# A change to a kernel

A Trainium2 kernel in raw Bass. Each change is traced through the code before it is run; then its result is given, and at the end why.

## The inputs

From the reference program:

~~~python
kernel_name = 'mk_adaln_d1_jaxref_r8_d1f5a4'
~~~

The reference program's inputs, by name, type and shape:

~~~text
L0_attn_x: float32 [2, 1024, 256]
L0_attn_Wq: float32 [256, 2048]
L0_attn_bq: float32 [2048]
L0_attn_Wk: float32 [256, 512]
L0_attn_bk: float32 [512]
L0_attn_Wv: float32 [256, 512]
L0_attn_bv: float32 [512]
L0_attn_Wo: float32 [2048, 256]
L0_attn_bo: float32 [256]
L0_ffn_w_gate: float32 [256, 8]
L0_ffn_w1: float32 [8, 256, 512]
L0_ffn_w3: float32 [8, 256, 512]
L0_ffn_w2: float32 [8, 512, 256]
L0_c: float32 [2, 256]
L0_wmod: float32 [256, 1536]
~~~

## The kernel

This version passes the check below. Parts that the changes do not touch are left out, as marked.

~~~python
import math
from contextlib import ExitStack
import numpy as np
import concourse.bass as bass
from concourse import mybir
from concourse.alu_op_type import AluOpType as ALU
B, S, E = 2, 1024, 256
NQ, NKV, HD = 16, 4, 128
HG = NQ // NKV
WINDOW = 64
NX, TOPK, INNER = 8, 2, 512
SOFTCAP, EPS = 30.0, 1e-5
P = 128
EC = E // P
TILES = S // P
ALL = B * TILES
TOKENS = B * S
HALF = TILES // 2
W_SCALE = 64.0
P_SCALE = 64.0
K_SCALE = 1.0 / math.sqrt(HD)
MASKED = -1e30
REGION = TOKENS + P
ROWS = NX * REGION + P
UNUSED_ROW = NX * REGION
SLOTS = 40
ROW = 2 * E + 2
SKIP = TOPK * TOKENS
HALVES = ALL // HALF
PER_HALF = NKV * HALF
UNITS = HALVES * PER_HALF
FIRST_SLOT, LAST_SLOT = -11, (HALVES - 1) * PER_HALF + 33
Q_AHEAD = 6
def ring_entries():
    at = {}
    for i, pair in enumerate([[("ln", 0, 0), ("ln", 0, 1)]]
                             + [[("k", 0, 2 * i), ("k", 0, 2 * i + 1)] for i in range(2)]
                             + [[("v", 0, 2 * i), ("v", 0, 2 * i + 1)] for i in range(2)]
                             + [[("q", 2 * i, 0), ("q", 2 * i + 1, 0)] for i in range(3)]):
        at[i - 9 if i else -10] = pair
    for k in range(UNITS - Q_AHEAD):
        at[k] = [("q", k + Q_AHEAD, 0)]
    for H in range(1, HALVES):
        first = PER_HALF * H
        for kind, slots in (("ln", (-17, -16)), ("v", (-13, -12, -11, -10)), ("k", (-7, -5, -4, -3))):
            for j, d in enumerate(slots):
                at.setdefault(first + d, []).append((kind, H, j))
    for H in range(HALVES):
        for d, e in ((23, ("lt", H, 0)), (24, ("lt", H, 1)), (26, ("lg", H, 0)), (30, ("rk", H, 0))):
            at.setdefault(PER_HALF * H + d, []).append(e)
    return at
RING = ring_entries()
assert max(map(len, RING.values())) <= 2
ORDER = [e for k in sorted(RING) for e in RING[k]]
ENTRIES = len(ORDER)
NTH = {e: n for n, e in enumerate(ORDER)}
VAL_AT = {e: n for n, e in enumerate(e for e in ORDER if e[0] == "v")}
ROPED = [e for e in ORDER if e[0] in "qk"]
SPLIT = [e for e in ORDER if e[0] in ("q", "k", "ln")]
NSPLIT = len(SPLIT)
ON_POOL = [e for k in sorted(RING) for e in RING[k] if e[0] in "qk" and k >= 0 and (e[0] == "k" or len(RING[k]) == 1)]
ON_VECTOR = [e for e in ROPED if e not in ON_POOL]
NZ, NA = 3, 4
NORMS = sorted([(FIRST_SLOT, "in", 0)] + [(PER_HALF * H - (19 if H == 1 else 22), "in", H) for H in range(1, HALVES)]
               + [(PER_HALF * H + 20, "out", H) for H in range(HALVES)])
NORM_AT = {slot: n for n, (slot, _, _) in enumerate(NORMS)}
X_ORDER = [0, 1, 2, 3, 4, 5, 6, 8, 10, 11, 12, 7, 9] + list(range(13, 3 * NX))
SPLIT_X = {59: [0], 60: [1], 61: [2], 62: [3], 63: [4], 64: [5, 6], 65: [7, 8], 66: [9, 10], 68: [11],
           69: [12, 13, 14], 73: [15, 16, 17]}
LATE_X = 18
assert sorted(X_ORDER) == list(range(3 * NX)) and sum(SPLIT_X.values(), []) == list(range(LATE_X))
ROPE_IN = 16 * 5
SMALL_IN = 16 * 11
POOL_READY = 7
def layer_kernel(nc, x, wq, bq, wk, bk, wv, bv, wo, bo, w_gate, w1, w3, w2, c_t, wmod,
# ... lines 76 to 78 left out
    ACT = mybir.ActivationFunctionType
    X = mybir.AxisListType.X
    routed = nc.dram_tensor("routed", [ROWS, ROW], f16).ap()
    results = nc.dram_tensor("results", [TOPK * TOKENS, E], f32).ap()
    with ExitStack() as ctx:
        def sb(name, shape, dt):
            return ctx.enter_context(nc.sbuf_tensor(name, shape, dt))
        def sem(name):
            return ctx.enter_context(nc.semaphore(name))
        PER_X = 6 * 1024
        region = sb("region", [P, NX * PER_X], f16)
        taken = [0]
        def carve(cols):
            at = taken[0]
            taken[0] += cols
            assert taken[0] <= NX * PER_X
            return region[:, at:at + cols]
# ... lines 96 to 99 left out
        KEYS = WINDOW + S
# ... lines 101 to 131 left out
        gates = sb("gates", [P, 4, B, E], f32)
# ... lines 133 to 146 left out
        G = [P, HALF, NX]
# ... lines 148 to 170 left out
        NST = 8
        def xst(n):
            return (stage, xstage, arot_stage, q_stage)[n % NST // 2][:, n % 2, :]
# ... lines 174 to 179 left out
        after = exps[:, 0, :, :].rearrange("p j n -> p (j n)")[:, 0:SLOTS * NX].rearrange(
            "p (s x) -> p s x", x=NX)
# ... lines 182 to 188 left out
        PAIRS = ALL // 2
        pair = region[:, 0:PAIRS * TOPK * 2 * E * 2].bitcast(f32).rearrange(
            "p (a k t n) -> p a k t n", a=PAIRS, k=TOPK, t=2)
        def bank(name):
            return ctx.enter_context(nc.psum_tensor(name, [P, 512], f32))
        ring = [bank("ring0"), bank("ring1")]
        score = [bank("score0"), bank("score1")]
        t_ps = bank("t_ps")
        o_ps = bank("o_ps")
        y_ps = [bank("y0"), bank("y1")]
        wmod_s = q_flat[:, 0:6144].bitcast(f32).rearrange("p (c n) -> p c n", c=EC)
        wide_c = probs[:, :, :, :].rearrange("p a j n -> p (a j n)")[:, 0:EC * B * P].rearrange(
            "p (c b n) -> p c b n", c=EC, b=B)
# ... lines 202 to 210 left out
        s_wmod_in = sem("wmod_in")
# ... lines 212 to 217 left out
        s_wide_done = sem("wide_done")
        s_mod_cols = sem("mod_cols")
        s_mod_wide = sem("mod_wide")
        s_wide_taken = sem("wide_taken")
# ... lines 222 to 228 left out
        s_wo_lo = sem("wo_lo")
# ... lines 230 to 296 left out
        def slot_list():
            return range(FIRST_SLOT, LAST_SLOT + 1)
        def norm_in(H):
            return xn if H == 0 else stage[:, 0, :].rearrange("p (t n) -> p t n", t=HALF)
        def tail_at(k, d):
            return next((H for H in range(HALVES) if k == PER_HALF * H + d), None)
        SPLIT_AT = {e: n for n, e in enumerate(SPLIT)}
        ROPED_AT = {e: n for n, e in enumerate(ROPED)}
        def rotated(e):
            return (s_rotated_pool, ON_POOL.index(e) + 1) if e in ON_POOL else (s_rotated, ON_VECTOR.index(e) + 1)
        def bias_of(e):
            kind, i, j = e
            return (i % PER_HALF) // HALF * HG + i % HG if kind == "q" else NQ + j
        def dest(e, s):
            kind, i, j = e
            src = arot[:, SPLIT_AT[e] % NA, :]
            if kind == "q":
                return (q_s[:, i // 4 % 2, s, :, i % 4, :], src.rearrange("p (t q) -> p t q", q=64))
            if kind == "k":
                return keys[:, j, s, WINDOW + 512 * (i % 2):WINDOW + 512 * (i % 2 + 1)], src
            return hT[:, s, j, 512 * (i % 2):512 * (i % 2 + 1)], src
        @block.sync
        def _(sp):
# ... lines 320 to 322 left out
            wmod_v = wmod.rearrange("(c p) n -> p c n", p=P)
            sp.dma_start(wmod_s[:, :, 0:512], wmod_v[:, :, 0:512]).then_inc(s_cols_in, 16)
            sp.dma_start(ident_f[:, :], ident).then_inc(s_ident_in, 16)
            sp.dma_start(wk_f, wk.rearrange("(c p) n -> p c n", p=P)).then_inc(s_wkv_in[0], 16)
# ... lines 327 to 330 left out
            sp.dma_start(wq_f, wq.rearrange("(c p) n -> p c n", p=P)).then_inc(s_wq_in, 16)
            sp.dma_start(wmod_s[:, :, 512:1536], wmod_v[:, :, 512:1536]).then_inc(s_wmod_in, 16)
            for dst, src in ((masks[:, :, :].bitcast(u16), mask_t), (ident_h[:, :], ident16),
                             (ident_b[:, :].bitcast(u16), identb),
# ... lines 335 to 343 left out
            for i in range(4):
                if i >= 2:
                    sp.wait_ge(s_wo_lo, i - 1)
                sp.dma_start(stage[:, i % 2, :].rearrange("p (h n) -> p h n", h=4),
                             wo[4 * i * HD:4 * (i + 1) * HD, :].rearrange("(h p) n -> p h n", p=P)
# ... lines 349 to 377 left out
            for e in range(NX):
                row = nc.sync.value_load(counts_i[0:1, e:e + 1], min_val=0, max_val=ROWS - P)
                sp.dma_start(routed[bass.ds(row, P), :], pad[:, :]).then_inc(s_pads_written, 16)
            sp.wait_ge(s_routed_rows, HALVES * TOPK * HALF * 16)
            sp.wait_ge(s_pads_written, 16 * (NX + 1))
            sp.wait_ge(s_slots_ready, 1)
            sp.wait_ge(s_expert_lo, 3 * NX - 2)
            def load_slot(i, a, first):
                row = nc.sync.value_load(slot_ri[0:1, bass.ds(i * 4 + a, 1)] if not isinstance(i, int)
                                         else slot_ri[0:1, a:a + 1], min_val=0, max_val=ROWS - P)
                if not first:
                    sp.wait_ge(s_y_written[a % 2], (i * 2 + a // 2 - 1) * 16)
                sp.dma_start(x_rows[:, a, :], routed[bass.ds(row, P), :]).then_inc(s_slot_in[a], 16)
# ... lines 391 to 399 left out
            for n in range(PAIRS):
                for k in range(TOPK):
                    sp.dma_start(pair[:, n, k, :, :], res_v[:, k, 2 * n:2 * n + 2, :]).then_inc(s_pair_in[n], 16)
            for n in range(PAIRS):
                sp.wait_ge(s_summed_up, n + 1)
# ... lines 405 to 407 left out
        def _(pe):
            mm = nc.tensor.matmul
            def three(out_ap, lhs, rhs, first, last):
                mm(out_ap, lhs(0), rhs(0), start=first, stop=False)
                mm(out_ap, lhs(0), rhs(1), start=False, stop=False)
                return mm(out_ap, lhs(1), rhs(0), start=False, stop=last)
            pe.wait_ge(s_cols_in, 16)
            pe.wait_ge(s_silu_done, 1)
            for v in range(4):
                for c in range(EC):
                    last = mm(score[0][:, B * v:B * (v + 1)], wmod_s[:, c, v * P:(v + 1) * P], silu_c[:, c, :],
                              start=(c == 0), stop=(c == EC - 1))
            last.then_inc(s_mod_cols, 1)
            def modulation():
                pe.wait_ge(s_wmod_in, 16)
                pe.wait_ge(s_wide_done, 1)
                for bb in range(B):
                    for half in range(2):
                        for c in range(EC):
                            last = mm((t_ps, o_ps, y_ps[0], y_ps[1])[2 * bb + half][:, :], wide_c[:, c, bb, :],
                                      wmod_s[:, c, 512 * (half + 1):512 * (half + 2)],
                                      start=(c == 0), stop=(c == EC - 1))
                        last.then_inc(s_mod_wide, 1)
            def entry(e):
                kind, i, j = e
                n = NTH[e]
                bank = ring[n % 2]
                if n >= 2:
                    pe.wait_ge(s_ring_freed, n - 1)
                if kind == "ln":
                    if i == 0:
                        pe.wait_ge(s_ident_in, 16)
                    pe.wait_ge(s_normed, i + 1)
                    for t in range(HALF):
                        last = nc.tensor.transpose(bank[:, t * P:(t + 1) * P], norm_in(i)[:, t, j * P:(j + 1) * P],
                                                   ident_f[:, :])
                elif kind in "kq":
                    half = i if kind == "k" else i // PER_HALF
                    cols = slice(half % 2 * 512, (half % 2 + 1) * 512)
                    if kind == "k":
                        w, at = wk_s, j * HD
                        if e == ("k", 0, 0):
                            pe.wait_ge(s_wkv_lo, 1)
                    else:
                        w, at = wq_s, bias_of(e) * HD
                        if i == 0:
                            pe.wait_ge(s_wq_lo, 2 * EC)
                    pe.wait_ge(s_split_lo, SPLIT_AT[("ln", half, 1)] + 1)
                    for c in range(EC):
                        last = three(bank[:, :], lambda s: w[:, s, c, at:at + HD],
                                     lambda s: hT[:, s, c, cols], c == 0, c == EC - 1)
                elif kind == "v":
                    at = (i % 2 * HALF + j) * P
                    rows = slice(at, at + P)
                    if e == ("v", 0, 0):
                        pe.wait_ge(s_wkv_lo, 2)
                    pe.wait_ge(s_split_lo, SPLIT_AT[("ln", i, 1)] + 1)
                    for c in range(EC):
                        last = three(bank[:, :], lambda s: hT[:, s, c, rows], lambda s: wv_s[:, s, c, :],
                                     c == 0, c == EC - 1)
                elif kind == "lt":
                    pe.wait_ge(s_h2_done, i + 1)
                    for t in range(2):
                        for c in range(EC):
                            last = nc.tensor.transpose(bank[:, (2 * t + c) * P:(2 * t + c + 1) * P],
                                                       xn[:, 2 * j + t, c * P:(c + 1) * P], ident_f[:, :])
                elif kind == "lg":
                    pe.wait_ge(s_ring_freed, NTH[("lt", i, 1)] + 1)
                    for t in range(HALF):
                        for c in range(EC):
                            at = (2 * (t % 2) + c) * P
                            last = mm(bank[:, t * NX:(t + 1) * NX], h2T[:, t // 2, at:at + P], wg_s[:, c, :],
                                      start=(c == 0), stop=(c == EC - 1))
                else:
                    pe.wait_ge(s_shifted_s, i + 1)
                    width = (HALF + 1) * NX
                    mm(bank[:, 0:width], lower_h[:, :], chosen[:, :, :].rearrange("p t n -> p (t n)"),
                       start=True, stop=False)
                    for t in range(HALF):
                        m = HALF - t
                        last = mm(bank[:, (t + 1) * NX:width].rearrange("p (t n) -> p t n", n=NX), ones_h[:, :],
                                  chosen[:, t:t + 1, :].to_broadcast([P, m, NX]), start=False, stop=(m == 1))
                last.then_inc(s_ring_filled, 1)
            def where(k):
                h = k // PER_HALF
                return h, k // HALF % NKV, HALF * (h % 2) + k % HALF
            def scores(k):
                h, g, t = where(k)
                if k >= 2:
                    pe.wait_ge(s_exped, k - 1)
                if k == 0:
                    pe.wait_ge(s_small_in, SMALL_IN)
                    pe.wait_ge(s_pool_ready, POOL_READY)
                if k % 4 == 0:
                    need = max(SPLIT_AT[("q", k + 3, 0)], SPLIT_AT[("k", h, g)])
                    pe.wait_ge(s_split_lo, need + 1)
                bank = score[k % 2]
                mm(bank[:, :], ident_b[:, :], masks[:, 1 if t == 0 else 0, :], start=True, stop=False)
                for blk in range(2):
                    for hp in range(2):
                        cols = bank[:, (2 * blk + hp) * P:(2 * blk + hp + 1) * P]
                        def kk(s):
                            if blk:
                                at = WINDOW + t * P
                                return keys[:, g, s, at:at + P]
                            v = keys[:, g, s, 0:P]
                            return bass.AP(v.tensor, v.offset + WINDOW + t * P,
                                           [list(v.ap[0]), [-WINDOW, 2], [1, WINDOW]])
                        def qq(s):
                            return q_s[:, k // 4 % 2, s, 2 * (t % HALF) + blk, 2 * hp:2 * hp + 2, :].rearrange(
                                "p h q -> p (h q)")
                        mm(cols, qq(0), kk(0), start=False, stop=False)
                        mm(cols, qq(0), kk(1), start=False, stop=False)
                        last = mm(cols, qq(1), kk(0), start=False, stop=(blk == 1 and hp == 1))
                last.then_inc(s_scored, 1)
            def transposed(k):
                pe.wait_ge(s_normalized, k + 1)
                if k == 0:
                    pe.wait_ge(s_wide_taken, 4)
                if k >= 1:
                    pe.wait_ge(s_pT_lo, k)
                for j in range(4):
                    last = nc.tensor.transpose(t_ps[:, j * P:(j + 1) * P], probs[:, k % 2, j, :], ident_f[:, :])
                last.then_inc(s_probs_t, 1)
            def attend(k):
# ... lines 533 to 536 left out
                if k % PER_HALF == 0:
                    pe.wait_ge(s_vals_crossed[h % 2], (h // 2 + 1) * 64)
                o_v = o_ps[:, :].rearrange("p (h n) -> p h n", h=HG)
                for blk in range(2):
                    v = vals_of[blk]
# ... lines 542 to 546 left out
            def project(k):
                h, g, t = where(k)
                u = k % 4
                pe.wait_ge(s_att_lo, k + 1)
                if h >= 1 and g == 0 and u % 2 == 0:
                    pe.wait_ge(s_y_taken, 2 * h - 1 + u // 2)
                if k == 0:
                    pe.wait_ge(s_wo_lo, 4)
                cols = y_ps[u // 2][:, (u % 2) * E:(u % 2 + 1) * E]
                for n in range(HG):
                    for i, (sa, sw) in enumerate(((0, 0), (0, 1), (1, 0))):
                        last = mm(cols, att[:, k % 2, sa, n, :], wo_s[:, sw, g * HG + n, :],
                                  start=(g == 0 and n == 0 and i == 0 and u % 2 == 0),
                                  stop=(g == 3 and n == 3 and i == 2), skip_group_check=True)
                last.then_inc(s_projected, 1)
            for k in slot_list():
                if k == -5:
                    modulation()
                if 0 <= k < UNITS:
                    scores(k)
                for e in RING.get(k, ()):
                    entry(e)
                if 0 <= k - 1 < UNITS:
                    transposed(k - 1)
                if 0 <= k - 2 < UNITS:
                    attend(k - 2)
                if 0 <= k - 3 < UNITS:
                    project(k - 3)
            pe.wait_ge(s_expert_lo, 3 * NX)
            pe.wait_ge(s_slots_ready, 1)
            x_ps, it_ps, d_ps = ring[0], t_ps, o_ps
            x_ps_h = x_ps[:, :].bitcast(f16)
            def rows_t(s, i, a, first):
                pe.wait_ge(s_slot_in[a], (i + 1) * 16)
                if not first:
                    pe.wait_ge(s_xT_done, s)
                for q in range(4):
                    last = nc.tensor.transpose(x_ps_h[:, q * P:(q + 1) * P], x_rows[:, a, q * P:(q + 1) * P],
                                               ident_h[:, :])
                last.then_inc(s_xT_ps, 1)
            def up(s, a, early):
                e = nc.tensor.value_load(slot_xi[0:1, bass.ds(s, 1)] if not isinstance(s, int)
                                         else slot_xi[0:1, s:s + 1], min_val=0, max_val=NX - 1)
                pe.wait_ge(s_xT_done, s + 1)
                if not early:
                    pe.wait_ge(s_inner_done, s - 1)
                for w, (bank, done) in enumerate(((score[a % 2], s_up_ps), (y_ps[a % 2], s_gate_ps))):
                    for c in range(EC):
                        last = three(bank[:, :], lambda q: xT[:, a % 2, (2 * q + c) * P:(2 * q + c + 1) * P],
                                     lambda q: region[:, bass.ds(e * PER_X + ((2 * w + q) * EC + c) * INNER, INNER)],
                                     c == 0, c == EC - 1)
                    last.then_inc(done, 1)
            def inner_t(s, a, first):
                pe.wait_ge(s_inner_done, s + 1)
                if not first:
                    pe.wait_ge(s_innerT_lo, s)
                for q in range(4):
                    last = nc.tensor.transpose(it_ps[:, q * P:(q + 1) * P], inner[:, a % 2, q * P:(q + 1) * P],
                                               ident_f[:, :])
                last.then_inc(s_innerT_ps, 1)
            def down(s, a, first):
                e = nc.tensor.value_load(slot_xi[0:1, bass.ds(s, 1)] if not isinstance(s, int)
                                         else slot_xi[0:1, s:s + 1], min_val=0, max_val=NX - 1)
                pe.wait_ge(s_innerT_lo, s + 1)
                if not first:
                    pe.wait_ge(s_y_out, s)
                for c in range(INNER // P):
                    last = three(d_ps[:, 0:E], lambda q: innerT[:, a % 2, q, c * P:(c + 1) * P],
                                 lambda q: region[:, bass.ds(e * PER_X + 4 * 1024 + q * 1024 + c * E, E)],
                                 c == 0, c == INNER // P - 1)
                last.then_inc(s_down_ps, 1)
            def slot(i, a, head):
                s = i * 4 + a
                rows_t(s, i, a, head and a == 0)
                if not head or a >= 2:
                    down(s - 2, a - 2, head and a == 2)
                if not head or a >= 1:
                    inner_t(s - 1, a - 1, head and a == 1)
                up(s, a, head and a < 2)
# ... lines 626 to 634 left out
        def _(act):
            A = nc.scalar.activation
            act.wait_ge(s_c_in, 16)
            A(silu_c[:, :, :], c_s[:, :, :], ACT.Silu).then_inc(s_silu_done, 1)
            def split_wkv(i):
                act.wait_ge(s_wkv_in[i], 16)
                A((wk_s, wv_s)[i][:, 0], (wk_f, wv_f)[i], ACT.Copy, scale=(W_SCALE * K_SCALE, W_SCALE)[i]
                  ).then_inc(s_wkv_hi, 1)
            def split_wq(c):
                if c == 0:
                    act.wait_ge(s_wq_in, 16)
                for n in range(2):
                    A(wq_s[:, 0, c, n * 1024:(n + 1) * 1024], wq_f[:, c, n * 1024:(n + 1) * 1024],
                      ACT.Copy, scale=W_SCALE).then_inc(s_wq_hi, 1)
            def split_wo(i):
                act.wait_ge(s_wo_in[i % 2], 16 * (i // 2 + 1))
                A(wo_s[:, 0, 4 * i:4 * (i + 1), :], stage[:, i % 2, :].rearrange("p (h n) -> p h n", h=4),
                  ACT.Copy, scale=W_SCALE).then_inc(s_wo_hi, 1)
            split_wkv(0)
            split_wkv(1)
            act.wait_ge(s_scaled_bias, 1)
            def split_expert(n):
# ... lines 657 to 666 left out
                at = m // 3 * PER_X + m % 3 * 2048
                A(region[:, at:at + 1024], xst(n), ACT.Copy, scale=W_SCALE).then_inc(s_expert_hi, 1)
            def swap(e):
                r, n = ROPED_AT[e], NTH[e]
                act.wait_ge(s_ring_filled, n + 1)
                if r >= NZ:
                    before, value = rotated(ROPED[r - NZ])
                    act.wait_ge(before, value)
                col = bias_of(e)
                z = zrot[:, r % NZ, :]
                bank = ring[n % 2]
                A(z[0:64], bank[64:P, :], ACT.Identity, bias=bias_c[64:P, col:col + 1])
                A(z[64:P], bank[0:64, :], ACT.Identity, bias=bias_c[0:64, col:col + 1]).then_inc(s_swapped, 1)
            for k in slot_list():
                if 0 <= k - 2 < UNITS:
                    u = k - 2
                    act.wait_ge(s_probs_t, u + 1)
                    if u >= 2:
                        act.wait_ge(s_att_ps, u - 1)
                    A(pT[:, u % 2, 0, :], t_ps[:, :], ACT.Copy, scale=P_SCALE).then_inc(s_pT_hi, 1)
                if 0 <= k - 3 < UNITS:
                    u = k - 3
# ... lines 689 to 694 left out
                if 0 <= k < UNITS:
# ... lines 696 to 701 left out
                    last.then_inc(s_exped, 1)
                for e in RING.get(k, ()):
                    if e[0] in "qk":
                        swap(e)
                    elif e[0] == "v":
                        act.wait_ge(s_ring_filled, NTH[e] + 1)
                        if e[1] >= 2:
                            act.wait_ge(s_att_ps, PER_HALF * (e[1] - 1))
                            if e[1] % 2 == 0 and e[2] == 3:
                                act.wait_ge(s_att_ps, PER_HALF * (e[1] - 1) + 1)
                        A(vals[:, 0, e[1] % 2 * HALF + e[2], :], ring[NTH[e] % 2][:, :], ACT.Copy,
                          scale=1 / W_SCALE).then_inc(s_val_hi, 1)
                for e in RING.get(k - 1, ()):
                    if e in SPLIT_AT:
                        if e[0] == "ln":
                            act.wait_ge(s_ring_freed, NTH[e] + 1)
                        else:
                            turned_sum, value = rotated(e)
                            act.wait_ge(turned_sum, value)
                        if e[0] == "q" and e[1] >= 8:
                            act.wait_ge(s_scored, e[1] // 4 * 4 - 4)
                        if e[0] == "k" and e[1] >= 2:
                            last_use = (PER_HALF * (e[1] - 1) + HALF * e[2] if e[1] % 2 == 0
                                        else PER_HALF * (e[1] - 2) + HALF * e[2] + 3)
                            act.wait_ge(s_scored, last_use + 1)
                        dst, src = dest(e, 0)
                        A(dst, src, ACT.Copy).then_inc(s_split_hi, 1)
                if k in (-9, -8):
                    split_wq(k + 9)
                if -7 <= k < -3:
                    split_wo(k + 7)
                if k == -4:
                    for bb in range(B):
                        for v in range(2):
                            act.wait_ge(s_mod_wide, 2 * bb + v + 1)
                            A(gates[:, 2 * v:2 * v + 2, bb, :],
                              (t_ps, o_ps, y_ps[0], y_ps[1])[2 * bb + v][:, :].rearrange("p (v n) -> p v n", v=2),
                              ACT.Copy).then_inc(s_wide_taken, 1)
                h = tail_at(k, 23)
                if h is not None:
                    act.wait_ge(s_h2_done, h + 1)
                    if h:
                        act.wait_ge(s_routed_rows, h * 128)
                    A(pay[:, :, 0:E], xn[:, :, :], ACT.Copy).then_inc(s_pay_hi, 1)
                h = tail_at(k, 27)
                if h is not None:
                    act.wait_ge(s_ring_freed, NTH[("lg", h, 0)] + 1)
                    A(capped[:, :, :], logit[:, :, :], ACT.Tanh, scale=1 / SOFTCAP).then_inc(s_capped_s, 1)
                h = tail_at(k, 30)
                if h is not None:
# ... lines 752 to 757 left out
            def inner_hi(s, a, early):
                act.wait_ge(s_innerT_ps, s + 1)
                if not early:
                    act.wait_ge(s_down_ps, s - 1)
                A(innerT[:, a % 2, 0, :], t_ps[:, :], ACT.Copy).then_inc(s_innerT_hi, 1)
            def result(s, half, a, early):
                act.wait_ge(s_down_ps, s + 1)
                if not early:
                    act.wait_ge(s_y_written[a % 2], half * 16)
                A(y_s[:, a % 2, :], o_ps[:, 0:E], ACT.Copy, scale=1 / W_SCALE).then_inc(s_y_out, 1)
            def slot(i, a, head):
                s = i * 4 + a
                if not head or a >= 1:
                    inner_hi(s - 1, a - 1, head and a < 3)
                if not head or a >= 2:
                    result(s - 2, i * 2 + a // 2 - 1, a - 2, head)
                act.wait_ge(s_up_ps, s + 1)
                if not head or a >= 2:
                    act.wait_ge(s_inner_done, s - 1)
                A(silu_g[:, a % 2, :], score[a % 2][:, :], ACT.Silu, scale=1 / W_SCALE
                  ).then_inc(s_silu_g_done, 1)
# ... lines 779 to 793 left out
        def _(dve):
            V = nc.vector
            done = [0]
            def link(ins):
                done[0] += 1
                ins.then_inc(s_vector_step, 1)
                dve.wait_ge(s_vector_step, done[0])
            S_ = V.scalar_tensor_tensor
            dve.wait_ge(s_silu_done, 1)
            for c in range(EC):
                last = V.tensor_copy(wide_c[:, c], silu_c[:, c, :].unsqueeze(2).to_broadcast([P, B, P]))
            last.then_inc(s_wide_done, 1)
            def modulation_and_biases():
                dve.wait_ge(s_mod_cols, 1)
                V.tensor_copy(mod_c[:, 0:2, :], score[0][:, 0:4].rearrange("p (c b) -> p c b", b=B))
                V.tensor_scalar(mod_c[:, 2:4, :], score[0][:, 4:8].rearrange("p (c b) -> p c b", b=B), 1.0, None,
                                ALU.add)
                dve.wait_ge(s_rope_in, ROPE_IN)
                V.tensor_scalar(bias_c[:, 0:NQ], bias_c[:, 0:NQ], W_SCALE, None, ALU.mult)
                V.tensor_scalar(bias_c[:, NQ:NQ + NKV], bias_c[:, NQ:NQ + NKV], W_SCALE * K_SCALE, None, ALU.mult)
                V.tensor_scalar(bias_c[:, NQ + NKV:NQ + 2 * NKV], bias_c[:, NQ + NKV:NQ + 2 * NKV], P_SCALE,
                                None, ALU.mult).then_inc(s_scaled_bias, 1)
                dve.wait_ge(s_scaled_bias, 1)
            def split_wk():
                dve.wait_ge(s_wkv_hi, 1)
                S_(wk_s[:, 1], wk_f, W_SCALE * K_SCALE, wk_s[:, 0], ALU.mult, ALU.subtract).then_inc(s_wkv_lo, 1)
            def split_wv():
                dve.wait_ge(s_wkv_hi, 2)
                S_(wv_s[:, 1], wv_f, W_SCALE, wv_s[:, 0], ALU.mult, ALU.subtract).then_inc(s_wkv_lo, 1)
            def split_wq(c):
                for n in range(2):
                    dve.wait_ge(s_wq_hi, 2 * c + n + 1)
                    S_(wq_s[:, 1, c, n * 1024:(n + 1) * 1024], wq_f[:, c, n * 1024:(n + 1) * 1024], W_SCALE,
                       wq_s[:, 0, c, n * 1024:(n + 1) * 1024], ALU.mult, ALU.subtract).then_inc(s_wq_lo, 1)
            def split_wo(i):
                dve.wait_ge(s_wo_hi, i + 1)
                S_(wo_s[:, 1, 4 * i:4 * (i + 1), :], stage[:, i % 2, :].rearrange("p (h n) -> p h n", h=4), W_SCALE,
                   wo_s[:, 0, 4 * i:4 * (i + 1), :], ALU.mult, ALU.subtract).then_inc(s_wo_lo, 1)
            def form_gates(i):
                gv = gates_flat[:, (0, 3)[i // 4 % 2], :]
# ... lines 834 to 849 left out
            def split_expert(n):
                dve.wait_ge(s_expert_hi, n + 1)
                at = X_ORDER[n] // 3 * PER_X + X_ORDER[n] % 3 * 2048
                S_(region[:, at + 1024:at + 2048], xst(n), W_SCALE, region[:, at:at + 1024],
                   ALU.mult, ALU.subtract).then_inc(s_expert_lo, 1)
            def xt(t, n=1):
                return x_flat[:, t * E:(t + n) * E]
            def statistics(n):
                _, which, H = NORMS[n]
                if which == "in":
                    dve.wait_ge(s_x_in[H], 16)
                else:
                    dve.wait_ge(s_y_done, 2 * H + 2)
                for i in range(HALF):
                    last = V.bn_stats(stats[:, i, :], xt(HALF * H + i))
                link(last)
                for i in range(HALF):
                    last = V.bn_aggr(mean_var[:, i, :], stats[:, i, :])
                link(last)
                V.tensor_scalar(var_eps[:, :], mean_var[:, :, 1], EPS, None, ALU.add).then_inc(s_variance, 1)
            def normalize(n):
                _, which, H = NORMS[n]
                dve.wait_ge(s_rstd_done, n + 1)
                if which == "in":
                    for i in range(HALF):
                        last = V.tensor_scalar(norm_in(H)[:, i, :], xt(HALF * H + i), mean_var[:, i, 0:1],
                                               rstd[:, i:i + 1], ALU.subtract, ALU.mult)
                    last.then_inc(s_normed, 1)
                else:
                    for i in range(HALF):
                        last = S_(xn[:, i, :], xt(HALF * H + i), mean_var[:, i, 0:1], gates[:, 2, H // 2, :],
                                  ALU.subtract, ALU.mult)
                    last.then_inc(s_scaled, 1)
            def modulate(H):
                dve.wait_ge(s_scaled, H + 1)
                for i in range(HALF):
                    last = S_(xn[:, i, :], xn[:, i, :], rstd[:, i:i + 1], gates[:, 1, H // 2, :], ALU.mult, ALU.add)
                last.then_inc(s_h2_done, 1)
            def take(e):
                kind, i, j = e
                n = NTH[e]
                bank = ring[n % 2]
                if e in SPLIT_AT and SPLIT_AT[e] >= NA:
                    dve.wait_ge(s_split_lo, SPLIT_AT[e] - NA + 1)
                if kind in "kq":
                    col = bias_of(e)
                    half = (i if kind == "k" else i // PER_HALF) % 2
                    dve.wait_ge(s_swapped, ROPED_AT[e] + 1)
                    last = S_(arot[:, SPLIT_AT[e] % NA, :], bank[:, :], bias_c[:, col:col + 1],
                              cos_s[:, half * 512:(half + 1) * 512], ALU.add, ALU.mult)
                elif kind == "v":
                    dve.wait_ge(s_val_hi, VAL_AT[e] + 1)
# ... lines 902 to 920 left out
            def rotate(e):
                r, a = ROPED_AT[e], arot[:, SPLIT_AT[e] % NA, :]
                dve.wait_ge(s_turned, r + 1)
                dve.wait_ge(s_ring_freed, NTH[e] + 1)
                V.tensor_tensor(a, a, zrot[:, r % NZ, :], ALU.add).then_inc(s_rotated, 1)
            def low(e):
                dve.wait_ge(s_split_hi, SPLIT_AT[e] + 1)
                (hi, src), (lo, _) = dest(e, 0), dest(e, 1)
                V.tensor_tensor(lo, src, hi, ALU.subtract).then_inc(s_split_lo, 1)
            def residual(h, q):
                dve.wait_ge(s_projected, PER_HALF * h + 12 + 2 * q + 2)
                dve.wait_ge(s_residual, HALF * h + 2 * q + 2)
                ga2 = gates[:, 0, h // 2, :].unsqueeze(1).to_broadcast([P, 2, E])
                tmp2 = xn[:, 2 * q:2 * q + 2, :]
                V.tensor_tensor(tmp2, y_ps[q][:, :].rearrange("p (t n) -> p t n", t=2), ga2, ALU.mult
                                ).then_inc(s_y_taken, 1)
                dve.wait_ge(s_y_taken, 2 * h + q + 1)
                x2 = xt(HALF * h + 2 * q, 2).rearrange("p (t n) -> p t n", t=2)
                V.tensor_tensor(x2, x2, tmp2, ALU.add).then_inc(s_y_done, 1)
            def pick(one, score_ap):
                link(V.tensor_reduce(best[:, :], score_ap, X, ALU.max))
                link(V.tensor_tensor(key[:, :, :], score_ap, best[:, :].unsqueeze(2).to_broadcast(G),
                                      ALU.is_equal))
                link(V.tensor_tensor(key[:, :, :], key[:, :, :], rev_s[:, :].unsqueeze(1).to_broadcast(G),
                                      ALU.mult))
                link(V.tensor_reduce(gw[:, :], key[:, :, :], X, ALU.max))
                link(V.tensor_tensor(one[:, :, :], key[:, :, :], gw[:, :].unsqueeze(2).to_broadcast(G),
                                      ALU.is_equal))
            def gate_choice(h):
                dve.wait_ge(s_capped_s, h + 1)
                pick(one1, capped[:, :, :])
                V.tensor_tensor(shifted[:, :, :], capped[:, :, :], best[:, :].unsqueeze(2).to_broadcast(G),
                                ALU.subtract)
                link(S_(tmp[:, :, :], one1[:, :, :], -4.0, capped[:, :, :], ALU.mult, ALU.add))
            def second_choice(h):
                pick(one2, tmp[:, :, :])
                V.tensor_tensor(chosen[:, 0:HALF, :], one1[:, :, :], one2[:, :, :], ALU.add
                                ).then_inc(s_shifted_s, 1)
            def gate_weights(h):
                dve.wait_ge(s_gate_exp, h + 1)
                link(V.tensor_reduce(gsum[:, :], eg[:, :, :], X, ALU.add))
                link(V.reciprocal(ginv[:, :], gsum[:, :]))
                for k, one in enumerate((one1, one2)):
                    link(V.tensor_tensor(tmp[:, :, :], eg[:, :, :], one[:, :, :], ALU.mult))
                    link(V.tensor_reduce(gw[:, :], tmp[:, :, :], X, ALU.add))
                    link(V.tensor_tensor(weight[:, k, HALF * h:HALF * (h + 1)], gw[:, :], ginv[:, :],
                                          ALU.mult))
            def placing(h):
                if h:
                    dve.wait_ge(s_routed_rows, h * 128)
                for k, one in enumerate((one1, one2)):
                    link(V.tensor_tensor(tmp[:, :, :], place[:, :, :], one[:, :, :], ALU.mult))
                    link(V.tensor_reduce(gplace[:, :], tmp[:, :, :], X, ALU.add))
                    last = V.tensor_copy(rows_i[:, k, :], gplace[:, :])
                    if k == 0:
                        link(last)
                last.then_inc(s_placed, 1)
            def row_max(k):
                if 0 <= k < UNITS:
                    dve.wait_ge(s_scored, k + 1)
                    V.tensor_reduce(neg_max[:, k % 2, :], score[k % 2][:, :].rearrange("p (j n) -> p j n", j=4),
                                    X, ALU.max, negate=True).then_inc(s_maxed, 1)
            for k in slot_list():
# ... lines 984 to 991 left out
                if 0 <= k - 2 < UNITS:
                    u = k - 2
                    dve.wait_ge(s_pT_hi, u + 1)
                    S_(pT[:, u % 2, 1, :], t_ps[:, :], P_SCALE, pT[:, u % 2, 0, :], ALU.mult, ALU.subtract
                       ).then_inc(s_pT_lo, 1)
                if not hurry:
                    row_max(k)
                if 0 <= k - 3 < UNITS:
                    u = k - 3
                    g = u // HALF % NKV
                    dve.wait_ge(s_att_hi, u + 1)
                    S_(att[:, u % 2, 1].rearrange("p h n -> p (h n)"), o_ps[:, :],
                       bias_c[:, NQ + NKV + g:NQ + NKV + g + 1],
                       att[:, u % 2, 0].rearrange("p h n -> p (h n)"), ALU.add, ALU.subtract
                       ).then_inc(s_att_lo, 1)
                if not hurry:
                    for e in RING.get(k - 1, ()):
                        take(e)
                if 0 <= k < UNITS:
                    dve.wait_ge(s_exped, k + 1)
                    V.reciprocal(inv_sum[:, k % 2, :], row_sum[:, k % 2, :]).then_inc(s_summed, 1)
                for e in RING.get(k - 1, ()):
                    if e in ON_VECTOR:
                        rotate(e)
                for e in RING.get(k - 2, ()):
                    if e in SPLIT_AT:
                        low(e)
                if k == -9:
                    split_wv()
                if k in (-8, -7):
                    split_wq(k + 8)
                if -6 <= k < -2:
                    split_wo(k + 6)
                if k == FIRST_SLOT:
                    statistics(0)
                    normalize(0)
                elif k in NORM_AT:
                    statistics(NORM_AT[k])
                elif k - 1 in NORM_AT and k - 1 != FIRST_SLOT:
                    normalize(NORM_AT[k - 1])
                if -2 <= k < 3:
                    if k == -2:
                        dve.wait_ge(s_wide_taken, 4)
                        dve.wait_ge(s_small_in, SMALL_IN)
                    form_gates(2 * k + 4)
# ... lines 1037 to 1067 left out
            SG = [P, SLOTS, NX]
# ... lines 1069 to 1086 left out
            def inner_lo(s, a):
                dve.wait_ge(s_innerT_hi, s + 1)
                V.tensor_tensor(innerT[:, a % 2, 1, :], t_ps[:, :], innerT[:, a % 2, 0, :], ALU.subtract
                                ).then_inc(s_innerT_lo, 1)
# ... lines 1091 to 1120 left out
        def _(pool):
            Q = nc.gpsimd
# ... lines 1123 to 1129 left out
            def rsqrt(n):
                pool.wait_ge(s_variance, n + 1)
                Q.tensor_tensor(rstd[:, :], var_eps[:, :], power[:, :], ALU.pow).then_inc(s_rstd_done, 1)
            def set_places(h, c, rows):
                pool.wait_ge(s_pay_lo, h + 1)
                pool.wait_ge(s_placed, h + 1)
                if h + c and rows is pay:
                    pool.wait_ge(s_routed_rows, (2 * h + c) * 64)
                Q.tensor_copy(rows[:, :, 2 * E:ROW].bitcast(i32),
                              tok_s[:, c, HALF * h:HALF * (h + 1)].unsqueeze(2)).then_inc(s_place_set, 1)
            def route(h, c, rows, tiles):
                pool.wait_ge(s_place_set, 2 * h + c + 1)
                for i in tiles:
                    Q.indirect_dma_start(
                        routed, bass.IndirectOffsetOnAxis(ap=rows_i[:, c, i:i + 1].bitcast(u32), axis=0),
                        rows[:, i, :], None).then_inc(s_routed_rows, 16)
            for k in slot_list():
                for e in RING.get(k - 1, ()):
                    if e in ON_POOL:
                        a, r = arot[:, SPLIT_AT[e] % NA, :], ROPED_AT[e]
                        pool.wait_ge(s_turned, r + 1)
                        pool.wait_ge(s_ring_freed, NTH[e] + 1)
                        Q.tensor_tensor(a, a, zrot[:, r % NZ, :], ALU.add).then_inc(s_rotated_pool, 1)
                if 0 <= k < UNITS:
                    pool.wait_ge(s_summed, k + 1)
                    if k >= 2:
                        pool.wait_ge(s_probs_t, k - 1)
                    Q.tensor_tensor(probs[:, k % 2], exps[:, k % 2],
                                    inv_sum[:, k % 2, :].unsqueeze(2).to_broadcast([P, 4, P]), ALU.mult
                                    ).then_inc(s_normalized, 1)
                for e in RING.get(k, ()):
                    if e in ROPED_AT:
                        r = ROPED_AT[e]
                        half = (e[1] if e[0] == "k" else e[1] // PER_HALF) % 2
                        z = zrot[:, r % NZ, :]
                        pool.wait_ge(s_swapped, r + 1)
                        Q.tensor_tensor(z, z, sin_s[:, half * 512:(half + 1) * 512], ALU.mult
                                        ).then_inc(s_turned, 1)
                if k == -6:
                    pool.wait_ge(s_wq_lo, 2 * EC)
                    Q.memset(valx[:, :, 0, :], 0.0).then_inc(s_pool_ready, 1)
                if k in NORM_AT:
                    rsqrt(NORM_AT[k])
                if 4 <= k % (2 * PER_HALF) < 4 + TILES and 0 <= k < UNITS:
                    b = k // (2 * PER_HALF)
                    t = b * TILES + k % (2 * PER_HALF) - 4
                    if t == b * TILES:
                        pool.wait_ge(s_gates_ready, 1)
                        pool.wait_ge(s_normed, 2 * b + 2)
                    Q.tensor_tensor(x_s[:, t, :], x_s[:, t, :], ga_bo[:, b, :], ALU.add).then_inc(s_residual, 1)
                if k == PER_HALF * (HALVES - 1) + 26:
                    pool.wait_ge(s_pay_lo, HALVES)
                    Q.tensor_copy(pay_again[:, :, 0:2 * E], pay[:, :, 0:2 * E])
                for d, c, tiles in ((32, 0, (0, 1)), (33, 0, (2, 3)), (35, 1, (0, 1)), (36, 1, (2, 3))):
                    if (h := tail_at(k, d)) is not None and h < HALVES - 1:
                        if tiles[0] == 0:
                            set_places(h, c, pay)
                        route(h, c, pay, tiles)
                if k == PER_HALF * (HALVES - 1) + 32:
                    set_places(HALVES - 1, 0, pay)
                    set_places(HALVES - 1, 1, pay_again)
                    route(HALVES - 1, 0, pay, range(HALF))
                    route(HALVES - 1, 1, pay_again, range(HALF))
            def scatter(s, a):
                pool.wait_ge(s_y_out, s + 1)
                Q.indirect_dma_start(results,
                                     bass.IndirectOffsetOnAxis(ap=x_rows[:, a, 2 * E:ROW].bitcast(u32), axis=0),
                                     y_s[:, a % 2, :], None, bounds_check=TOPK * TOKENS - 1, oob_is_err=False
                                     ).then_inc(s_y_written[s % 2], 16)
            for s in range(SLOTS):
                scatter(s, s % 4)
            for n in range(PAIRS):
                pool.wait_ge(s_mixed, n + 1)
                x2 = x_s[:, 2 * n:2 * n + 2, :]
                Q.tensor_tensor(x2, x2, pair[:, n, 0], ALU.add).then_inc(s_summed_up, 1)
def _pairs_last(a, heads):
    n = a.shape[-1]
    return a.reshape(a.shape[:-1] + (heads, HD // 2, 2)).swapaxes(-1, -2).reshape(a.shape[:-1] + (n,))
def _constants():
    bf16_bits = lambda v: (np.ascontiguousarray(v, np.float32).view(np.uint32) >> 16).astype(np.uint16)
    f32 = np.float32
    half = HD // 2
# ... lines 1212 to 1219 left out
    tile = lambda e, o: np.tile(np.hstack([e, e, o, o]), (2, 1))
# ... lines 1221 to 1229 left out
def kernel(**inputs):
# ... lines 1231 to 1245 left out
    for name, v in given.items():
        v = np.ascontiguousarray(v)
        arrays[f"in_{name}"] = v
        args[name] = nc.dram_tensor(f"in_{name}", v.shape, _mybir.dt.from_np(v.dtype), kind="ExternalInput").ap()
    out = nc.dram_tensor("out", (TOKENS, E), _mybir.dt.float32, kind="ExternalOutput").ap()
# ... lines 1251 to 1254 left out
~~~

## The check

Each version is built for the chip and then run in the instruction-level simulator with its race detector on. The run must end, and the outputs must be finite and agree with the reference within bounds. A version can fail by a data race, a semaphore race, a deadlock, NaN or inf, wrong values, a read of memory that it has not written, or a refusal by the build. The simulator fills memory that was never written with NaN and refuses most reads of bytes that still belong to an earlier tile.

## Change 1, to the kernel above

~~~diff
--- before.py
+++ after.py
@@ -29,17 +29,18 @@
 HALVES = ALL // HALF
 PER_HALF = NKV * HALF
 UNITS = HALVES * PER_HALF
-FIRST_SLOT, LAST_SLOT = -11, (HALVES - 1) * PER_HALF + 33
+FIRST_SLOT, LAST_SLOT = -9, (HALVES - 1) * PER_HALF + 33
 Q_AHEAD = 6
 def ring_entries():
     at = {}
-    for i, pair in enumerate([[("ln", 0, 0), ("ln", 0, 1)]]
-                             + [[("k", 0, 2 * i), ("k", 0, 2 * i + 1)] for i in range(2)]
-                             + [[("v", 0, 2 * i), ("v", 0, 2 * i + 1)] for i in range(2)]
-                             + [[("q", 2 * i, 0), ("q", 2 * i + 1, 0)] for i in range(3)]):
-        at[i - 9 if i else -10] = pair
+    for i, pair in enumerate([[("ln", 0, 0), ("ln", 0, 1)], [], [("k", 0, 0), ("v", 0, 0)],
+                              [("v", 0, 1), ("v", 0, 2)], [("v", 0, 3), ("q", 0, 0)], [("q", 1, 0), ("q", 2, 0)],
+                              [("q", 3, 0), ("q", 4, 0)], [("q", 5, 0)]]):
+        at[FIRST_SLOT + 1 + i] = pair
     for k in range(UNITS - Q_AHEAD):
         at[k] = [("q", k + Q_AHEAD, 0)]
+    for j, k in enumerate((1, 2, 7)):
+        at[k].append(("k", 0, j + 1))
     for H in range(1, HALVES):
         first = PER_HALF * H
         for kind, slots in (("ln", (-17, -16)), ("v", (-13, -12, -11, -10)), ("k", (-7, -5, -4, -3))):
@@ -58,7 +59,7 @@
 ROPED = [e for e in ORDER if e[0] in "qk"]
 SPLIT = [e for e in ORDER if e[0] in ("q", "k", "ln")]
 NSPLIT = len(SPLIT)
-ON_POOL = [e for k in sorted(RING) for e in RING[k] if e[0] in "qk" and k >= 0 and (e[0] == "k" or len(RING[k]) == 1)]
+ON_POOL = [e for k in sorted(RING) for e in RING[k] if e[0] in "qk" and (k >= 0 or e[1] % 2 == 0) and (k < 0 or e[0] == "k" or len(RING[k]) == 1)]
 ON_VECTOR = [e for e in ROPED if e not in ON_POOL]
 NZ, NA = 3, 4
 NORMS = sorted([(FIRST_SLOT, "in", 0)] + [(PER_HALF * H - (19 if H == 1 else 22), "in", H) for H in range(1, HALVES)]
@@ -418,16 +419,14 @@
                     last = mm(score[0][:, B * v:B * (v + 1)], wmod_s[:, c, v * P:(v + 1) * P], silu_c[:, c, :],
                               start=(c == 0), stop=(c == EC - 1))
             last.then_inc(s_mod_cols, 1)
-            def modulation():
-                pe.wait_ge(s_wmod_in, 16)
-                pe.wait_ge(s_wide_done, 1)
-                for bb in range(B):
-                    for half in range(2):
-                        for c in range(EC):
-                            last = mm((t_ps, o_ps, y_ps[0], y_ps[1])[2 * bb + half][:, :], wide_c[:, c, bb, :],
-                                      wmod_s[:, c, 512 * (half + 1):512 * (half + 2)],
-                                      start=(c == 0), stop=(c == EC - 1))
-                        last.then_inc(s_mod_wide, 1)
+            def modulation(i):
+                if i == 0:
+                    pe.wait_ge(s_wmod_in, 16)
+                    pe.wait_ge(s_wide_done, 1)
+                for c in range(EC):
+                    last = mm((t_ps, o_ps, y_ps[0], y_ps[1])[i][:, :], wide_c[:, c, i // 2, :],
+                              wmod_s[:, c, 512 * (i % 2 + 1):512 * (i % 2 + 2)], start=(c == 0), stop=(c == EC - 1))
+                last.then_inc(s_mod_wide, 1)
             def entry(e):
                 kind, i, j = e
                 n = NTH[e]
@@ -560,12 +559,12 @@
                                   stop=(g == 3 and n == 3 and i == 2), skip_group_check=True)
                 last.then_inc(s_projected, 1)
             for k in slot_list():
-                if k == -5:
-                    modulation()
                 if 0 <= k < UNITS:
                     scores(k)
                 for e in RING.get(k, ()):
                     entry(e)
+                if -6 <= k < -2:
+                    modulation(k + 6)
                 if 0 <= k - 1 < UNITS:
                     transposed(k - 1)
                 if 0 <= k - 2 < UNITS:
@@ -718,6 +717,8 @@
                         else:
                             turned_sum, value = rotated(e)
                             act.wait_ge(turned_sum, value)
+                        if e == ("q", 0, 0):
+                            act.wait_ge(s_mod_wide, 4)
                         if e[0] == "q" and e[1] >= 8:
                             act.wait_ge(s_scored, e[1] // 4 * 4 - 4)
                         if e[0] == "k" and e[1] >= 2:
@@ -726,17 +727,16 @@
                             act.wait_ge(s_scored, last_use + 1)
                         dst, src = dest(e, 0)
                         A(dst, src, ACT.Copy).then_inc(s_split_hi, 1)
-                if k in (-9, -8):
-                    split_wq(k + 9)
-                if -7 <= k < -3:
-                    split_wo(k + 7)
-                if k == -4:
-                    for bb in range(B):
-                        for v in range(2):
-                            act.wait_ge(s_mod_wide, 2 * bb + v + 1)
-                            A(gates[:, 2 * v:2 * v + 2, bb, :],
-                              (t_ps, o_ps, y_ps[0], y_ps[1])[2 * bb + v][:, :].rearrange("p (v n) -> p v n", v=2),
-                              ACT.Copy).then_inc(s_wide_taken, 1)
+                if k in (-7, -6):
+                    split_wq(k + 7)
+                if -5 <= k < -1:
+                    split_wo(k + 5)
+                if -6 <= k < -2:
+                    bb, v = divmod(k + 6, 2)
+                    act.wait_ge(s_mod_wide, k + 7)
+                    A(gates[:, 2 * v:2 * v + 2, bb, :],
+                      (t_ps, o_ps, y_ps[0], y_ps[1])[k + 6][:, :].rearrange("p (v n) -> p v n", v=2),
+                      ACT.Copy).then_inc(s_wide_taken, 1)
                 h = tail_at(k, 23)
                 if h is not None:
                     act.wait_ge(s_h2_done, h + 1)
@@ -871,6 +871,8 @@
                 _, which, H = NORMS[n]
                 dve.wait_ge(s_rstd_done, n + 1)
                 if which == "in":
+                    if H == 1:
+                        dve.wait_ge(s_wo_lo, 3)
                     for i in range(HALF):
                         last = V.tensor_scalar(norm_in(H)[:, i, :], xt(HALF * H + i), mean_var[:, i, 0:1],
                                                rstd[:, i:i + 1], ALU.subtract, ALU.mult)
@@ -1016,12 +1018,12 @@
                 for e in RING.get(k - 2, ()):
                     if e in SPLIT_AT:
                         low(e)
-                if k == -9:
+                if k == -7:
                     split_wv()
-                if k in (-8, -7):
-                    split_wq(k + 8)
-                if -6 <= k < -2:
-                    split_wo(k + 6)
+                if k in (-6, -5):
+                    split_wq(k + 6)
+                if -4 <= k < 0:
+                    split_wo(k + 4)
                 if k == FIRST_SLOT:
                     statistics(0)
                     normalize(0)
@@ -1165,7 +1167,7 @@
                         pool.wait_ge(s_swapped, r + 1)
                         Q.tensor_tensor(z, z, sin_s[:, half * 512:(half + 1) * 512], ALU.mult
                                         ).then_inc(s_turned, 1)
-                if k == -6:
+                if k == -4:
                     pool.wait_ge(s_wq_lo, 2 * EC)
                     Q.memset(valx[:, :, 0, :], 0.0).then_inc(s_pool_ready, 1)
                 if k in NORM_AT:
~~~

### Trace

1. Hunks in order:
- FIRST_SLOT goes from -11 to -9. The prologue of RING is rebuilt, and three k entries move to slots 1, 2 and 7.
- ON_POOL gains the negative-slot entries with even `e[1]`.
- `modulation(i)` runs one PSUM bank per slot, -6 to -3 (t_ps, o_ps, y0, y1; s_mod_wide).
- ACT waits s_mod_wide 4 before the q0 split. split_wq, split_wo and the gates copies change slots.
- DVE normalize for H=1 waits s_wo_lo 3. split_wv, split_wq and split_wo shift.
- The Pool memset of valx moves from -6 to -4.

2. Ring contents, with HALF=4, PER_HALF=16, UNITS=64. Slot -8: ln00, ln01. -7: empty. -6: k0, v0. -5: v1, v2. -4: v3, q0. -3: q1, q2. -2: q3, q4. -1: q5 plus ln(1,0), because 16-17=-1. 0: q6, ln(1,1). 1: q7, k1. 2: q8, k2. 3 to 6: q9..q12, each with a v of H=1. 7: q13, k3. 9: q15 with the first k of H=1. The tail entries at 23, 24, 26 and 30 meet only a q, since H=2 uses 15, 16, 19-22, 25, 27-29. No slot exceeds two, so the assert holds. q0..q63 and k0..k3 each appear once.

3. Are the keys ready when used? `need = max(SPLIT_AT[("q", k + 3, 0)], SPLIT_AT[("k", h, g)])`. Split numbers: ln 0, 1; k0 2; q0..q5 3..8; ln10 9; q6 10; ln11 11; q7 12; k1 13; q8 14; k2 15; q9..q12 16..19; q13 20; k3 21; q14 22; q15 23. scores(0) waits 7. scores(4) waits 14, and k1's low runs in DVE slot 3. scores(8) waits 19 (q11). scores(12) waits 24. Each producer slot precedes its consumer, and the max covers the moved k.

4. Can ring banks stall? `if n >= 2: pe.wait_ge(s_ring_freed, n - 1)`. Numbers: ln 0, 1; k0 2; v0 3; v1 4; v2 5; v3 6; q0 7; q1 8; q2 9. v1 waits 3 (k0 taken, DVE slot -5). v2 waits 4 (v0 taken, same slot, after s_val_hi from ACT slot -6). q2 waits 8 (q0 taken, DVE slot -3). Each of these takes needs only an ACT swap or copy of the preceding slot. The lines that free v inside take are partly left out; the other waits index them by NTH.

5. Can the three-deep zrot ring deadlock? `if r >= NZ` waits for `rotated(ROPED[r - NZ])`. r: k0 0, q0 1, q1 2, q2 3, q3 4, q4 5, q5 6, q6 7, q7 8, k1 9, q8 10, k2 11. q2 (slot -3) waits k0, done by Pool in slot -5. q3 waits q0, Pool slot -3. The tightest is q4, in ACT slot -2: it waits q1, rotated by DVE in slot -2 after take(q1), take(q2). Those takes need swaps from ACT slot -3, and s_turned 3 comes from Pool slot -3. k2 in ACT slot 2 waits q7 on DVE in slot 2; DVE first waits s_exped 3, which ACT issues before its ring loop in that slot. k3 (r 17) waits q11 (r 14). Acyclic.

6. Do the two rotated counters match their engines? ON_POOL is now k0, q0, q2, q4, then k1, k2 and k3 among later entries. q1, q3, q5, and q6, q7, q8, q13 (length-two slots) are on DVE. Pool tests `if e in ON_POOL` in ring order and DVE `if e in ON_VECTOR` in ring order, so index plus one equals the increment. Each semaphore keeps one incrementing engine.

7. Does arot's four-deep reuse hold? take waits `SPLIT_AT[e] - NA + 1`. q4 (7), taken in DVE slot -1, waits 4: q0's low, DVE slot -2. k2 (15) in slot 3 waits 12: ln11's low, slot 2. k3 (21) in slot 8 waits 18: q10's low, slot 6. All are earlier in the DVE stream.

8. wmod_s lies in q_flat; does q0's split overwrite it under modulation? `act.wait_ge(s_mod_wide, 4)` now precedes the q0 write, and all other q writes follow on ACT or wait for s_split_hi. modulation(3) is issued in PE slot -3 after q1 and q2, and q2 needs only take(q0), which does not need q0's split because SPLIT_AT 3 is below NA. No cycle.

9. Modulation banks. ACT copy i waits `k + 7`, that is 1..4, and reads bank i while PE writes bank i+1; the Trainium skill confines a collision to one bank and quadrant. transposed(0) still waits s_wide_taken 4, covering t_ps. o_ps and y follow through probs and pT. wide_c lives in probs; Pool writes probs only after s_summed, hence after exps that ACT runs past its wait for s_mod_wide 4.

10. stage[:, 0] holds wo part 2, and norm_in(1) writes it in DVE slot -2 (statistics at -3). split_wo(2) now runs on DVE in that same slot, earlier in the loop body. Does issue order suffice? It need not: `dve.wait_ge(s_wo_lo, 3)` waits for its completion, which follows s_wo_hi 3, the ACT read. Part 3 uses stage[:, 1]. SP reloads stage 0 after s_wo_lo 1 and stage 1 after 2, from DVE slots -4 and -3; ACT needs them at -3 and -2. No cycle.

11. Weights. PE q0 waits s_wq_lo 4, given by DVE slots -6 and -5; v0 waits s_wkv_lo 2, from slot -7. split_wq keeps its distance from FIRST_SLOT, but v0 and its ACT write of vals move earlier, to FIRST_SLOT+3, level with the first DVE split_wq. Could wq_f share bytes with vals? Its placement is left out. The memset of valx waits `s_wq_lo, 2 * EC`, pointing to valx as the overlap, and that wait stays. SP lines written after the wo loop also follow s_wo_lo 2, which DVE gives after all split_wq.

12. Is hT of half 0 still intact for k3 at slot 7? ln of H=1 writes columns 512 onward; H=2 returns to columns 0 at slots 15 and 16, after q15 at slot 9. wk_s serves later halves too, so it survives.

13. Form_gates in DVE slot -2 waits s_wide_taken 4 from ACT slot -3. project(0) waits s_wo_lo 4 from DVE slot -1. scores(0) waits s_pool_ready 7, whose last increment is Pool slot -4 behind s_wq_lo from slot -5. All reachable.

14. No printed line yields a fault. The riskiest access is norm_in(1) over stage[:, 0], closed by `dve.wait_ge(s_wo_lo, 3)`, with the q0 write over wmod_s next, closed by the s_mod_wide 4 wait. What remains is the unseen placement of wq_f. The forecast is a pass.

Verdict before the run: it passes the check (chance of passing: 80 in 100).

### Result

The version deadlocked.

~~~text
DeadlockException: Deadlock detected!
simulate(): machine quiescent with 46 timeline(s) still parked — deadlock:
  core 0 I-5439: parked on SemWait { wait: SyncWait { sync_type: semaphore, id: 137, ant_name: Some("maxed"), wait_mode: sem_ge_imm, wait_value: Some(1), wait_reg: None }, receive_overhead_ns: 8 }
  core 0 I-591: parked on SemWait { wait: SyncWait { sync_type: semaphore, id: 133, ant_name: Some("split_lo"), wait_mode: sem_ge_imm, wait_value: Some(7), wait_reg: None }, receive_overhead_ns: 29 }
[cut]
~~~

## Trying a fix

The printed part of the cut message shows two waits: `split_lo` for 7 and `maxed` for 1. The first matches `scores(0)` on PE: `need` is `SPLIT_AT[("q", 3, 0)]`, which is 6. The second is likely ACT's left-out exponential of unit 0. The rebuilt prologue puts q3 in slot -2, so `low(e)`, driven by `RING.get(k - 2, ())`, supplies count 7 only in DVE slot 0. There `row_max(0)` stands before it and waits `s_scored` 1, which `scores(0)` must give. Before the change q3 sat in slot -3 and its low part ran in slot -1. A repair must issue q3's low part before `row_max(0)`. Moving q3 to slot -3 would displace v3, whose crossing is left out, so the low parts of slot -2 move to DVE slot -1.

~~~diff
--- before.py
+++ after.py
@@ -1016,5 +1016,8 @@
                     if e in ON_VECTOR:
                         rotate(e)
-                for e in RING.get(k - 2, ()):
+                lows = () if k == 0 else RING.get(k - 2, ())
+                if k == -1:
+                    lows = list(lows) + RING[-2]
+                for e in lows:
                     if e in SPLIT_AT:
                         low(e)
~~~

Counts 7 and 8 now come in DVE slot -1, in the same order. They wait for ACT's splits in slot -1, which need q3 rotated earlier by DVE and q4 rotated by Pool after `take(q4)`; neither needs unit 0. Each low part still runs once, and every operand keeps its semaphore wait. The remaining risk is a later fault that the early stop hid, in the moved k entries or the unseen overlap of `wq_f`; a pass is more likely. Chance of passing: 77 in 100.

The patched version passed the check.

The run confirms that placing the low parts of q3 and q4 in DVE slot -1 cures the deadlock and that no later fault stood behind it in this check; the patched version was not run on a chip. With the patch, DVE waits in slot -1 for the splits of q3 and q4 before `split_wo` and `form_gates`. "There `row_max(0)` stands before it" holds whether the left-out `hurry` is true or false. By the code, the head of DVE slot 0 would also serve; no run tested that.

## Why change 1 failed

The deciding rule is in the code: each engine meets its waits in program order. In DVE slot 0 the printed `dve.wait_ge(s_exped, k + 1)` stands before `low(e)`. The exponentials of unit 0 follow its maximum, which needs the scores; the ACT lines that wait for the maximum are left out, but the parked wait for `maxed` 1 in the message agrees with this. So the order is wrong wherever the left-out `hurry` lines put `row_max`. Before the change, q3's place in slot -3 protected these lines.

A chip would hang too; the Trainium skill's page on debugging hangs lists unsatisfiable semaphore waits as a cause.

The trace in hindsight. Step 3 went wrong. It computed "scores(0) waits 7" and then wrote "Each producer slot precedes its consumer" without placing q3's low. Step 2 already had q3 in slot -2, which puts that low in the consumer's own slot. The step located a low only for k1, where the producer does come a slot early.

Step 13 checked the s_wo_lo and s_pool_ready waits and ended "All reachable", leaving out the s_split_lo wait of `scores(0)`. Step 5's "Acyclic" holds for the zrot ring it examined, but that ring is not the one that stalled. Step 14's "No printed line yields a fault" falls with step 3: the s_split_lo wait of `scores(0)`, the s_exped wait and the later call of `low(e)` are all printed.

The slot arithmetic of steps 2 and 7 recounts correctly. The trace named no second fault, and the patched version met none in the check.

To carry over. When a software-pipelined prologue is shortened, place the last producer of the first steady-state wait in its actual slot, with its stage delay added. If that is the consumer's own slot or a later one, check whether waits fed by the consumer stand before it in the producing engine's program.
